# A change to a kernel

A Trainium2 kernel in Tile for eight cores. Each change is traced through the code before it is run; then its result is given, and at the end why.

## The inputs

From the reference program:

~~~python
kernel_name = 'mk_recurrent_d1_jaxref_r8_9edaf7'
_drawn_inputs = setup_float32
def setup_float32(seed: int=0):
    np.random.seed(seed)
    _w = jnp.asarray
    def _L0_attn_setup():
        import jax, jax.numpy as jnp
        import numpy as np
        import math
        B, S, D = (1, 256, 512)
        H, KV, HD = (32, 8, 128)
        GROUPS = H // KV
        SYS_LEN, IMG_LEN = (35, 72)
        ENH, SUP = (1.5, 0.5)
        ROPE_BASE = 10000.0
        def _rope_cos_sin(seq_len, dtype):
            inv_freq = 1.0 / ROPE_BASE ** (jnp.arange(0, HD, 2, dtype=jnp.float32) / HD)
            pos = jnp.arange(seq_len, dtype=jnp.float32)
            freqs = pos[:, None] * inv_freq[None, :]
            emb = jnp.concatenate([freqs, freqs], axis=-1)
            return (jnp.cos(emb).astype(dtype), jnp.sin(emb).astype(dtype))
        def _rotate_half(x):
            x1, x2 = (x[..., :HD // 2], x[..., HD // 2:])
            return jnp.concatenate([-x2, x1], axis=-1)
        key = jax.random.key(0)
        ks = jax.random.split(key, 5)
        scale = 0.02
        return {'hidden_states': jax.random.normal(ks[0], (B, S, D), dtype=jnp.float32), 'wq': jax.random.normal(ks[1], (H * HD, D), dtype=jnp.float32) * scale, 'wk': jax.random.normal(ks[2], (KV * HD, D), dtype=jnp.float32) * scale, 'wv': jax.random.normal(ks[3], (KV * HD, D), dtype=jnp.float32) * scale, 'wo': jax.random.normal(ks[4], (D, H * HD), dtype=jnp.float32) * scale}
    _L0_attn_in = _L0_attn_setup()
    def _L0_ffn_setup():
        import jax, jax.numpy as jnp
        import numpy as np
        LORA_SCALE = 16.0 / jnp.sqrt(16.0)
        TOP_K = 2
        key = jax.random.key(0)
        k1, k2, k3, k4 = jax.random.split(key, 4)
        B_, S, D, O, E, R = (4, 256, 512, 512, 4, 16)
        x = jax.random.normal(k1, (B_, S, D), dtype=jnp.float32)
        router_w = jax.random.normal(k2, (E, D), dtype=jnp.float32) * 0.02
        A = jax.random.normal(k3, (E, R, D), dtype=jnp.float32) * 0.02
        B = jax.random.normal(k4, (O,), dtype=jnp.float32)
        B = jax.random.normal(k4, (E, O, R), dtype=jnp.float32) * 0.02
        return {'x': x, 'router_w': router_w, 'A': A, 'B': B}
    _L0_ffn_in = _L0_ffn_setup()
    _d = {'L0_attn_hidden_states': _L0_attn_in['hidden_states'], 'L0_attn_wq': _L0_attn_in['wq'], 'L0_attn_wk': _L0_attn_in['wk'], 'L0_attn_wv': _L0_attn_in['wv'], 'L0_attn_wo': _L0_attn_in['wo'], 'L0_ffn_router_w': _L0_ffn_in['router_w'], 'L0_ffn_A': _L0_ffn_in['A'], 'L0_ffn_B': _L0_ffn_in['B']}
    _x0 = _d['L0_attn_hidden_states']
    _d['L0_attn_hidden_states'] = jax.random.normal(jax.random.fold_in(jax.random.key(0), 1), (8, 256, 512), dtype=_x0.dtype)
    del _x0
    return _d
def setup_float32(seed=0):
    import zlib
    import numpy as np
    out = dict(_drawn_inputs(seed))
    spreads = {}
    factors = {'L0_attn_wq': 8.0,
     'L0_attn_wk': 8.0,
     'L0_attn_wv': 8.0,
     'L0_attn_wo': 8.0,
     'L0_ffn_router_w': 8.0,
     'L0_ffn_A': 8.0,
     'L0_ffn_B': 8.0}
    for name, (base, spread) in spreads.items():
        noise = np.random.default_rng([zlib.crc32(name.encode()), seed]).standard_normal(out[name].shape)
        drawn = base * np.exp(spread * noise) if base else spread * noise
        out[name] = jnp.asarray(drawn.astype(out[name].dtype))
    for name, factor in factors.items():
        out[name] = (out[name] * factor).astype(out[name].dtype)
    return out
def setup_inputs():
    return {k: jnp.asarray(v).astype(jnp.bfloat16) for k, v in setup_float32(0).items()}
~~~

## The kernel

This version passes the check below.

~~~python
import numpy as np
from concourse import mybir
import concourse.bass as bass
from concourse import dve_ops
from concourse.libnrt import PhysicalAddress, get_dma_mask_from_physical, logical_to_physical_core_id
F32 = mybir.dt.float32
BF = mybir.dt.bfloat16
HF = mybir.dt.float16
ALU = mybir.AluOpType
ACT = mybir.ActivationFunctionType
AX = mybir.AxisListType
NG = 8
P = 128
ROWS = 107
NARM = 256
def input_shard_spec():
    return {"L0_attn_hidden_states": (("core_a", "core_b", "hbm"), None, None)}
def _tables():
    inv = 1.0 / 10000.0 ** (np.arange(0, 128, 2, dtype=np.float64) / 128)
    fr = np.arange(256, dtype=np.float64)[:, None] * inv[None]
    cos = np.concatenate([np.cos(fr), np.cos(fr)], -1).T
    sin = np.concatenate([np.sin(fr), -np.sin(fr)], -1).T
    ks = np.where(np.arange(256) < 35, 0.5, np.where(np.arange(256) < ROWS, 1.5, 1.0))
    ksb = np.broadcast_to(ks[None], (128, 256))
    a = np.concatenate([cos, sin, ksb], 1).astype(np.float16)
    q = np.arange(128)[:, None]
    k = np.arange(128)[None]
    tri = np.where(q >= k, 0.0, -1e30)
    mask = np.concatenate([np.zeros((128, 128)), tri], 1)
    sm = np.where(q >= ROWS, ks[None, :128], 1.0)
    e = np.arange(4)
    lo = np.broadcast_to((e[None, :] < e[:, None]).astype(np.float64).reshape(1, 16), (128, 16))
    b = np.concatenate([mask, sm, lo], 1).astype(np.float32)
    return np.ascontiguousarray(a), np.ascontiguousarray(b)
def kernel(tc, ins, outs):
    nc = tc.nc
    x = ins["L0_attn_hidden_states"]
    wq, wk, wv, wo = (ins["L0_attn_" + n] for n in ("wq", "wk", "wv", "wo"))
    rw, fA, fB = ins["L0_ffn_router_w"], ins["L0_ffn_A"], ins["L0_ffn_B"]
    out = outs[0]
    ta, tb = _tables()
    tabA = nc.inline_tensor(ta, name="tab_a")
    tabB = nc.inline_tensor(tb, name="tab_b")
    with tc.sbuf_pool(name="w", bufs=1) as wp, tc.sbuf_pool(name="act", bufs=2) as ap, \
            tc.psum_pool(name="acc", bufs=1) as pacc, tc.psum_pool(name="pp", bufs=2) as pp:
        GR = [(1, 2), (2, 4), (4, 6), (6, 8)]
        NB = [6, 10, 10, 10]
        R = [wp.tile([P, 8, n * 128], BF, name=f"R{p}") for p, n in enumerate(NB)]
        fin = wp.tile([P, 2, 8, 512], BF, name="fin")
        fz = fin[:].rearrange("p t r d -> p (t r d)")
        nc.gpsimd.memset(fz[:, 0:4096], 0.0)
        nc.vector.memset(fz[:, 4096:8192], 0.0)
        with tc.collective(replica_groups=[list(range(8))], shared_outs=[r[:] for r in R] + [fin[:, 0], fin[:, 1]], sems=6) as cc:
            xs = wp.tile([P, 2, 512], BF, name="xs")
            nc.sync.dma_start(out=xs[:], in_=x[0].rearrange("(j p) d -> p j d", p=P))
            pid = nc.sync.partition_id()
            wqg = wq.rearrange("(g r) d -> r g d", g=8)
            wog = wo.rearrange("r (g c) -> r g c", g=8)
            shq = wp.tile([P, 7, 256], BF, name="shq")
            sho = wp.tile([P, 7, 256], BF, name="sho")
            shk = wp.tile([P, 4, 128], BF, name="shk")
            shv = wp.tile([P, 4, 128], BF, name="shv")
            wk0 = wp.tile([P, 512], BF, name="wk0")
            wv0 = wp.tile([P, 512], BF, name="wv0")
            wq0 = wp.tile([P, 4, 512], BF, name="wq0")
            wo0 = wp.tile([P, 4, 512], BF, name="wo0")
            tA = wp.tile([P, 768], HF, name="tA")
            tB = wp.tile([P, 400], F32, name="tB")
            def share(eng, pid, lo, hi):
                hi_, lo_ = pid // 2, pid % 2
                eng.dma_start(out=shq[:, lo - 1:hi - 1], in_=wqg[bass.ds(hi_ * 128, 128), lo:hi, bass.ds(lo_ * 256, 256)])
                eng.dma_start(out=sho[:, lo - 1:hi - 1], in_=wog[bass.ds(hi_ * 128, 128), lo:hi, bass.ds(lo_ * 256, 256)])
                ck = (pid % 4) * 128
                for w_, s_ in ((wk, shk), (wv, shv)):
                    if lo == 1:
                        eng.dma_start(out=s_[:, 0], in_=w_[128:256, bass.ds(ck, 128)])
                    else:
                        w2 = w_[256:1024].rearrange("(q b r) d -> r b q d", b=2, r=128)
                        eng.dma_start(out=s_[:, 1:4], in_=w2[:, bass.ds(pid // 4, 1), :, bass.ds(ck, 128)].rearrange("r b q d -> r (b q) d"))
            nc.scalar.dma_start(out=wk0[:], in_=wk[0:128])
            nc.scalar.dma_start(out=wv0[:], in_=wv[0:128])
            wq0v = wq[0:512].rearrange("(h r) d -> r h d", h=4)
            nc.scalar.dma_start(out=wq0[:, 0:2], in_=wq0v[:, 0:2])
            nc.scalar.dma_start(out=wq0[:, 2:4], in_=wq0v[:, 2:4])
            nc.scalar.dma_start(out=tA[:], in_=tabA[:])
            share(nc.sync, pid, 1, 2)
            share(nc.sync, pid, 2, 8)
            nc.sync.dma_start(out=wo0[:], in_=wo[:, 0:512].rearrange("(o r) c -> r o c", o=4))
            nc.sync.dma_start(out=tB[:], in_=tabB[:])
            ar = wp.tile([68, 512], BF, name="ar")
            nc.sync.dma_start(out=ar[0:64], in_=fA.rearrange("e r d -> (e r) d"))
            nc.sync.dma_start(out=ar[64:68], in_=rw[:])
            bl = wp.tile([P, 16, 16], BF, name="bl")
            nc.sync.dma_start(out=bl[:], in_=fB.rearrange("e (o p) r -> p (e o) r", p=P))
            bn = wp.tile([P, 4, 4, 16], BF, name="bn")
            cosb = tA[:, 0:256].unsqueeze(1)
            sinb = tA[:, 256:512].unsqueeze(1)
            ksb = tA[:, 512:768]
            mask = tB[:, 0:256]
            smat = tB[:, 256:384]
            lowm = tB[:, 384:400]
            ident = wp.tile([P, P], BF, name="ident")
            nc.gpsimd.memset(ident[:], 0.0)
            nc.gpsimd.affine_select(out=ident[:], in_=ident[:], pattern=[[-1, P]], compare_op=ALU.not_equal, fill=1.0, base=0, channel_multiplier=1)
            identh = wp.tile([P, P], HF, name="identh")
            nc.vector.tensor_copy(identh[:], ident[:])
            mhalf = wp.tile([P, 2], F32, name="mhalf")
            nc.vector.memset(mhalf[:], -0.5)
            warm = wp.tile([P, 1], F32, name="warm")
            nc.scalar.activation(warm[:], mhalf[:, 0:1], ACT.Exp)
            st = wp.tile([P, 2, 6], F32, name="st")
            mv = wp.tile([P, 2, 2], F32, name="mv")
            rstd = wp.tile([P, 2], F32, name="rstd")
            xn = wp.tile([P, 2, 512], HF, name="xn")
            xT = wp.tile([P, 4, 256], HF, name="xT")
            def ln():
                for j in range(2):
                    nc.vector.bn_stats(st[:, j], xs[:, j])
                    nc.vector.bn_aggr(mv[:, j], st[:, j])
                nc.vector.tensor_scalar(out=rstd[:], in0=mv[:, :, 1], scalar1=1e-5, scalar2=None, op0=ALU.add)
                nc.gpsimd.tensor_tensor(rstd[:], rstd[:], mhalf[:], op=ALU.pow)
            def ln2():
                for j in range(2):
                    nc.vector.tensor_scalar(out=xn[:, j], in0=xs[:, j], scalar1=mv[:, j, 0:1], scalar2=rstd[:, j:j + 1], op0=ALU.subtract, op1=ALU.mult)
            def ln_t():
                xps = pp.tile([P, 4, 256], HF, tag="sc", name="xps")
                for j in range(2):
                    for i in range(4):
                        nc.tensor.transpose(xps[:, i, j * 128:(j + 1) * 128], xn[:, j, i * 128:(i + 1) * 128], identh[:])
                nc.vector.tensor_copy(xT[:], xps[:])
            def evac(eng, dst, src):
                if eng == "v":
                    nc.vector.tensor_copy(dst, src)
                else:
                    nc.scalar.copy(dst, src)
            def prep(p, lo_b, hi_b, tag, eng):
                lo, hi = GR[p]
                blocks = []
                for w_ in (shq, sho):
                    for g in range(lo, hi):
                        blocks += [w_[:, g - 1, 0:128], w_[:, g - 1, 128:256]]
                blocks += [shk[:, p], shv[:, p]]
                ps = pp.tile([P, (hi_b - lo_b) * 128], BF, tag=tag, name="wps")
                for i in range(lo_b, hi_b):
                    nc.tensor.transpose(ps[:, (i - lo_b) * 128:(i - lo_b + 1) * 128], blocks[i], ident[:])
                evac(eng, srcs[p][:, lo_b * 128:hi_b * 128], ps[:])
            def send(p):
                inc = cc.remote_dma_broadcast_einops(R[p][:], srcs[p][:], remote_sem=cc.sems[p], repeat="R p f -> S p R f")
                cc.wait_inc(cc.sems[p], inc, acquire=[R[p][:]])
            srcs = [wp.tile([P, n * 128], BF, name=f"src{p}") for p, n in enumerate(NB)]
            wkv0T = wp.tile([P, 8, 128], BF, name="wkv0T")
            wq0T = wp.tile([P, 4, 4, 128], BF, name="wq0T")
            wo0T = wp.tile([P, 4, 512], BF, name="wo0T")
            def own_kv(tag, eng):
                ps = pp.tile([P, 1024], BF, tag=tag, name="wps")
                for i in range(4):
                    nc.tensor.transpose(ps[:, i * 128:(i + 1) * 128], wk0[:, i * 128:(i + 1) * 128], ident[:])
                for i in range(4):
                    nc.tensor.transpose(ps[:, 512 + i * 128:512 + (i + 1) * 128], wv0[:, i * 128:(i + 1) * 128], ident[:])
                evac(eng, wkv0T[:].rearrange("p a b -> p (a b)"), ps[:])
            def own_q(hp, tag, eng):
                ps = pp.tile([P, 2, 4, 128], BF, tag=tag, name="wps")
                for hh in range(2):
                    for i in range(4):
                        nc.tensor.transpose(ps[:, hh, i], wq0[:, 2 * hp + hh, i * 128:(i + 1) * 128], ident[:])
                evac(eng, wq0T[:, 2 * hp:2 * hp + 2], ps[:])
            def own_o(hp, tag, eng):
                ps = pp.tile([P, 2, 512], BF, tag=tag, name="wps")
                for hh in range(2):
                    h = 2 * hp + hh
                    for o in range(4):
                        nc.tensor.transpose(ps[:, hh, o * 128:(o + 1) * 128], wo0[:, o, h * 128:(h + 1) * 128], ident[:])
                evac(eng, wo0T[:, 2 * hp:2 * hp + 2], ps[:])
            def loc(g):
                for p, (lo, hi) in enumerate(GR):
                    if lo <= g < hi:
                        return R[p], g - lo, hi - lo
            def wq_l(g, h, ki):
                if g == 0:
                    return wq0T[:, h, ki]
                r, gi, ng = loc(g)
                o = (2 * gi + ki % 2) * 128
                return r[:, 2 * h + ki // 2, o:o + 128]
            def wkv_l(g, ki, v):
                if g == 0:
                    return wkv0T[:, 4 * v + ki]
                r, gi, ng = loc(g)
                o = (4 * ng + v) * 128
                return r[:, 4 * gi + ki, o:o + 128]
            def wo_r(g, h):
                if g == 0:
                    return wo0T[:, h]
                r, gi, ng = loc(g)
                o = (2 * ng + 2 * gi + h % 2) * 128
                return r[:, bass.DynSlice(h // 2, 4, step=2), o:o + 128]
            s = [pacc.tile([P, 512], F32, name=f"s{t}") for t in range(2)]
            T = [dict() for _ in range(NG)]
            isq = -1.0 / np.sqrt(128.0)
            def proj_kv(g):
                d = T[g]
                raw = d["raw"] = ap.tile([P, 5, 256], HF, tag="raw", name="raw", bufs=2)
                v16 = d["v"] = ap.tile([P, 2, 128], HF, tag="v16", name="v16", bufs=4)
                kv = pp.tile([P, 512], F32, tag="pj", name="kv")
                for i in range(4):
                    nc.tensor.matmul(kv[:, 0:256], wkv_l(g, i, 0), xT[:, i], start=(i == 0), stop=(i == 3))
                for j in range(2):
                    for i in range(4):
                        nc.tensor.matmul(kv[:, 256 + j * 128:384 + j * 128], xT[:, i, j * 128:(j + 1) * 128], wkv_l(g, i, 1), start=(i == 0), stop=(i == 3))
                d["kv"] = kv
            def ev_kv(g):
                d = T[g]
                nc.scalar.copy(d["raw"][:, 0], d["kv"][:, 0:256])
                nc.scalar.copy(d["v"][:].rearrange("p a b -> p (a b)"), d["kv"][:, 256:512])
            def proj_q(g, hp):
                qp = T[g]["qp%d" % hp] = pp.tile([P, 2, 256], F32, tag="pj", name="qp")
                for hh in range(2):
                    for i in range(4):
                        nc.tensor.matmul(qp[:, hh], wq_l(g, 2 * hp + hh, i), xT[:, i], start=(i == 0), stop=(i == 3))
            def ev_q(g, hp):
                nc.scalar.copy(T[g]["raw"][:, 2 * hp + 1:2 * hp + 3], T[g]["qp%d" % hp][:])
            def rope_part(g, a, b, eng):
                d = T[g]
                raw = d["raw"]
                n = b - a
                if a == 0:
                    d["qk"] = ap.tile([P, 5, 256], HF, tag="qk", name="qk", bufs=3)
                    d["kp"] = ap.tile([P, 256], HF, tag="kp", name="kp", bufs=3)
                qk = d["qk"]
                t1 = ap.tile([P, n, 256], HF, tag="t1%d" % (n == 3), name="t1")
                t2 = ap.tile([P, n, 256], HF, tag="t2%d" % (n == 3), name="t2")
                nc.vector.tensor_tensor(t1[:], raw[:, a:b], cosb.to_broadcast([P, n, 256]), op=ALU.mult)
                nc.vector.tensor_tensor(t2[0:64], raw[64:128, a:b], sinb[64:128].to_broadcast([64, n, 256]), op=ALU.mult)
                nc.vector.tensor_tensor(t2[64:128], raw[0:64, a:b], sinb[0:64].to_broadcast([64, n, 256]), op=ALU.mult)
                eng.tensor_tensor(qk[:, a:b], t1[:], t2[:], op=ALU.add)
                if a == 0:
                    eng.tensor_tensor(d["kp"][:], qk[:, 0], ksb, op=ALU.mult)
            def rope(g, hp):
                rope_part(g, 0, 3, nc.gpsimd) if hp == 0 else rope_part(g, 3, 5, nc.gpsimd)
            def score0(g, tag="sc"):
                d = T[g]
                qk = d["qk"]
                d["mx"] = [ap.tile([P, 1], F32, tag=f"mx{i}", name=f"mx{i}", bufs=3) for i in range(8)]
                d["sums"] = ap.tile([P, 8], F32, tag="sums", name="sums", bufs=3)
                d["rinv"] = ap.tile([P, 8], F32, tag="rinv", name="rinv", bufs=3)
                d["pr"] = ap.tile([P, 4, 384], HF, tag="pr", name="pr", bufs=2)
                d["pn"] = ap.tile([P, 4, 384], HF, tag="pn", name="pn", bufs=2)
                d["sm"] = ap.tile([P, 4, 384], F32, tag="sm", name="sm", bufs=2)
                s0 = d["s0"] = pp.tile([P, 4, 128], F32, tag=tag, name="s0")
                for h in range(4):
                    nc.tensor.matmul(s0[:, h], qk[:, 1 + h, 0:128], qk[:, 0, 0:128], start=True, stop=True)
            def max0(g):
                d = T[g]
                s0 = d["s0"]
                nc.vector.tensor_tensor(s0[96:128, :, 0:ROWS], s0[96:128, :, 0:ROWS], smat[96:128, 0:ROWS].unsqueeze(1).to_broadcast([32, 4, ROWS]), op=ALU.mult)
                for h in range(4):
                    nc.vector.custom_op(dve_ops.TENSOR_TENSOR_REDUCE_ADD_MIN, out=d["sm"][:, h, 0:128], in0=s0[:, h], in1=mask[:, 128:256], s0=3e38, s1=isq, accum_out=d["mx"][h][:])
            def exp0(g, lo=0, hi=4):
                d = T[g]
                for h in range(lo, hi):
                    nc.scalar.activation(d["pr"][:, h, 0:128], d["sm"][:, h, 0:128], ACT.Exp, bias=d["mx"][h][:], scale=-1.0, accum_out=d["sums"][:, h:h + 1])
            def norm0(g, dve=False):
                d = T[g]
                nc.vector.reciprocal(d["rinv"][:, 0:4], d["sums"][:, 0:4])
                if dve:
                    for h in range(4):
                        nc.vector.tensor_scalar(out=d["pn"][:, h, 0:128], in0=d["pr"][:, h, 0:128], scalar1=d["rinv"][:, h:h + 1], scalar2=None, op0=ALU.mult)
                else:
                    nc.gpsimd.tensor_tensor(d["pn"][:, :, 0:128], d["pr"][:, :, 0:128], d["rinv"][:, 0:4].unsqueeze(2).to_broadcast([P, 4, 128]), op=ALU.mult)
            def score1(g, hp, tag="sc"):
                d = T[g]
                qk, kp = d["qk"], d["kp"]
                s1 = d["s1%d" % hp] = pp.tile([P, 2, 256], F32, tag=tag, name="s1")
                for hh in range(2):
                    nc.tensor.matmul(s1[:, hh], qk[:, 1 + 2 * hp + hh, 128:256], kp[:], start=True, stop=True)
            def max1(g, hp):
                d = T[g]
                s1 = d["s1%d" % hp]
                for hh in range(2):
                    h = 2 * hp + hh
                    nc.vector.custom_op(dve_ops.TENSOR_TENSOR_REDUCE_ADD_MIN, out=d["sm"][:, h, 128:384], in0=s1[:, hh], in1=mask, s0=3e38, s1=isq, accum_out=d["mx"][4 + h][:])
            def exp1(g, hp):
                d = T[g]
                for hh in range(2):
                    h = 2 * hp + hh
                    nc.scalar.activation(d["pr"][:, h, 128:384], d["sm"][:, h, 128:384], ACT.Exp, bias=d["mx"][4 + h][:], scale=-1.0, accum_out=d["sums"][:, 4 + h:5 + h])
            def norm1(g, hp, dve=False):
                d = T[g]
                a, b = 2 * hp, 2 * hp + 2
                nc.vector.reciprocal(d["rinv"][:, 4 + a:4 + b], d["sums"][:, 4 + a:4 + b])
                if dve:
                    for h in range(a, b):
                        nc.vector.tensor_scalar(out=d["pn"][:, h, 128:384], in0=d["pr"][:, h, 128:384], scalar1=d["rinv"][:, 4 + h:5 + h], scalar2=None, op0=ALU.mult)
                else:
                    nc.gpsimd.tensor_tensor(d["pn"][:, a:b, 128:384], d["pr"][:, a:b, 128:384], d["rinv"][:, 4 + a:4 + b].unsqueeze(2).to_broadcast([P, 2, 256]), op=ALU.mult)
            def pt_t(g, t, eng="v"):
                d = T[g]
                n = t + 1
                pt = d["pt"] = pp.tile([P, n, 4, 128], HF, tag="po", name="pt")
                for kt in range(n):
                    for h in range(4):
                        o = 0 if t == 0 else 128 + kt * 128
                        nc.tensor.transpose(pt[:, kt, h], d["pn"][:, h, o:o + 128], identh[:])
                pts = d["pts"] = ap.tile([P, n, 4, 128], HF, tag="pts" if t == 0 else "ptt", name="ptt", bufs=2 - t)
                evac(eng, pts[:], pt[:])
            def av_t(g, t):
                d = T[g]
                if "ob" not in d:
                    d["ob"] = ap.tile([P, 4, 256], HF, tag="ob", name="ob")
                ot = pp.tile([P, 4, 128], F32, tag="pj", name="ot")
                for kt in range(t + 1):
                    nc.tensor.matmul(ot[:], d["v"][:, kt], d["pts"][:, kt], start=(kt == 0), stop=(kt == t))
                nc.scalar.copy(d["ob"][:, :, t * 128:(t + 1) * 128], ot[:])
            def pt_(g, hp):
                d = T[g]
                pn = d["pn"]
                pt = d["pt"] = pp.tile([P, 2 * 384], HF, tag="po", name="pt")
                ptk0 = pt[:, 0:512].rearrange("p (h q) -> p h q", h=2)
                ptk1 = pt[:, 512:768].rearrange("p (h q) -> p h q", h=2)
                for hh in range(2):
                    h = 2 * hp + hh
                    nc.tensor.transpose(ptk0[:, hh, 0:128], pn[:, h, 0:128], identh[:])
                    nc.tensor.transpose(ptk0[:, hh, 128:256], pn[:, h, 128:256], identh[:])
                    nc.tensor.transpose(ptk1[:, hh], pn[:, h, 256:384], identh[:])
            def ev_pt(g, hp, eng="v"):
                d = T[g]
                pts = d["pts%d" % hp] = ap.tile([P, 2 * 384], HF, tag="pts", name="pts")
                evac(eng, pts[:], d["pt"][:])
            def av(g, hp):
                d = T[g]
                if hp == 0:
                    d["ob"] = ap.tile([P, 4, 256], HF, tag="ob", name="ob")
                pts, v16 = d["pts%d" % hp], d["v"]
                ot = d["ot"] = pp.tile([P, 2, 256], F32, tag="po", name="ot")
                nc.tensor.matmul(ot[:], v16[:, 0], pts[:, 0:512].rearrange("p (h q) -> p h q", h=2), start=True, stop=False)
                nc.tensor.matmul(ot[:, :, 128:256], v16[:, 1], pts[:, 512:768].rearrange("p (h q) -> p h q", h=2), start=False, stop=True)
            def ev_o(g, hp):
                nc.scalar.copy(T[g]["ob"][:, 2 * hp:2 * hp + 2], T[g]["ot"][:])
            def wout(g, hp, ts=(0, 1)):
                for h in (2 * hp, 2 * hp + 1):
                    for t in ts:
                        nc.tensor.matmul(s[t][:], T[g]["ob"][:, h, t * 128:(t + 1) * 128], wo_r(g, h), start=(g == 0 and h == 0), stop=(g == NG - 1 and h == 3))
            gsil = wp.tile([P, 2, 512], F32, name="gsil")
            arT = wp.tile([P, 4, 68], HF, name="arT")
            bT = wp.tile([64, 512], HF, name="bT")
            mid = wp.tile([P, 2, 68], F32, name="mid")
            ga = wp.tile([P, 2, 4, 4], F32, name="ga")
            gb = wp.tile([P, 2, 4, 4], F32, name="gb")
            rank = wp.tile([P, 2, 4], F32, name="rank")
            m1 = wp.tile([P, 2], F32, name="m1")
            ex = wp.tile([P, 2, 4], F32, name="ex")
            sm = wp.tile([P, 2], F32, name="sm")
            mg = wp.tile([P, 2, 64], HF, name="mg")
            mgT = wp.tile([64, 256], HF, name="mgT")
            def ffn_w():
                aps = pp.tile([P, 4, 68], BF, tag="pj", name="aps")
                for i in range(4):
                    nc.tensor.transpose(aps[:, i], ar[:, i * 128:(i + 1) * 128], ident[0:68, 0:68])
                nc.scalar.copy(arT[:], aps[:])
                bps = pp.tile([64, 512], BF, tag="sc", name="bps")
                for o in range(4):
                    nc.tensor.transpose(bps[:, o * 128:(o + 1) * 128], bn[:, o].rearrange("p e r -> p (e r)"), ident[:])
                nc.scalar.copy(bT[:], bps[:])
            def ffn_mid():
                mps = pp.tile([P, 2, 68], F32, tag="pj", name="mps")
                for t in range(2):
                    for i in range(4):
                        nc.tensor.matmul(mps[:, t], xT[:, i, t * 128:(t + 1) * 128], arT[:, i], start=(i == 0), stop=(i == 3))
                nc.scalar.copy(mid[:], mps[:])
            lg = mid[:, :, 64:68]
            tt = nc.vector.tensor_tensor
            gate = []
            for t in range(2):
                oth = mid[:, t, 64:68].unsqueeze(1).to_broadcast([P, 4, 4])
                me = mid[:, t, 64:68].unsqueeze(2).to_broadcast([P, 4, 4])
                gate.append(lambda t=t, oth=oth, me=me: tt(ga[:, t], oth, me, op=ALU.is_gt))
                gate.append(lambda t=t, oth=oth, me=me: tt(gb[:, t], oth, me, op=ALU.is_equal))
            gate.append(lambda: nc.vector.tensor_reduce(out=m1[:], in_=lg, axis=AX.X, op=ALU.max))
            gate.append(lambda: tt(gb[:], gb[:], lowm.rearrange("p (a b) -> p a b", a=4).unsqueeze(1).to_broadcast([P, 2, 4, 4]), op=ALU.mult))
            gate.append(lambda: tt(ex[:], lg, m1[:].unsqueeze(2).to_broadcast([P, 2, 4]), op=ALU.subtract))
            gate.append(lambda: tt(ga[:], ga[:], gb[:], op=ALU.add))
            gate.append(lambda: nc.scalar.activation(ex[:], ex[:], ACT.Exp))
            gate.append(lambda: nc.vector.tensor_reduce(out=rank[:], in_=ga[:], axis=AX.X, op=ALU.add))
            gate.append(lambda: nc.vector.scalar_tensor_tensor(ex[:], rank[:], 1.5, ex[:], op0=ALU.is_lt, op1=ALU.mult))
            gate.append(lambda: nc.vector.tensor_reduce(out=sm[:], in_=ex[:], axis=AX.X, op=ALU.add))
            gate.append(lambda: nc.vector.reciprocal(sm[:], sm[:]))
            gate.append(lambda: nc.vector.scalar_tensor_tensor(ex[:], ex[:], 2.0, sm[:].unsqueeze(2).to_broadcast([P, 2, 4]), op0=ALU.mult, op1=ALU.mult))
            for t in range(2):
                gate.append(lambda t=t: tt(mg[:, t].rearrange("p (e r) -> p e r", e=4), mid[:, t, 0:64].rearrange("p (e r) -> p e r", e=4), ex[:, t].unsqueeze(2).to_broadcast([P, 4, 16]), op=ALU.mult))
            def fill(n=1):
                for _ in range(n):
                    if gate:
                        gate.pop(0)()
            def ffn_g():
                gps = pp.tile([64, 256], HF, tag="pj", name="gps")
                for t in range(2):
                    nc.tensor.transpose(gps[:, t * 128:(t + 1) * 128], mg[:, t], identh[:])
                nc.scalar.copy(mgT[:], gps[:])
            def ffn_d(t):
                dp = pp.tile([P, 512], F32, tag="pj", name="dp")
                nc.tensor.matmul(dp[:], mgT[:, t * 128:(t + 1) * 128], bT[:], start=True, stop=True)
                nc.scalar.activation(gsil[:, t], dp[:], ACT.Tanh)
                nc.vector.scalar_tensor_tensor(gsil[:, t], gsil[:, t], 1.0, dp[:], op0=ALU.add, op1=ALU.mult)
            res = wp.tile([P, 2, 512], BF, name="res")
            def finish(t):
                nc.vector.tensor_tensor(gsil[:, t], s[t][:], gsil[:, t], op=ALU.mult)
                nc.vector.tensor_tensor(res[:, t], gsil[:, t], xs[:, t], op=ALU.add)
            def gather():
                for arm in tc.SwitchCoreId([mybir.EngineType.Pool], n=NARM):
                    rank = arm.logical % 8
                    chip = arm.logical - rank
                    me = arm.pa.phys
                    to = [logical_to_physical_core_id(chip + r, arm.node_id_4, trn_type="TRN2") for r in range(8)]
                    dst = PhysicalAddress.from_phys(to[0])
                    mask = get_dma_mask_from_physical(me, to[0])
                    total = sum(bin(get_dma_mask_from_physical(f, to[0])).count("1") for f in to)
                    for t in range(2):
                        cc.remote_dma(fin[:, t, rank], res[:, t], remote_sem=cc.sems[4 + t], pid=dst.pnc, routing_id=dst.rid, dma_engine_mask=mask)
                    if rank == 0:
                        for t in range(2):
                            cc.wait_inc(cc.sems[4 + t], total, acquire=[fin[:, t]])
            E = mybir.EngineType
            with tc.manual_schedule(engines={E.PE, E.Activation, E.DVE, E.Pool}):
                ln()
                own_kv("pj", "s")
                own_q(0, "sc", "s")
                ln2()
                ln_t()
                own_q(1, "pj", "s")
                prep(0, 0, 6, "po", "v")
                send(0)
                proj_kv(0)
                ev_kv(0)
                rope_part(0, 0, 1, nc.vector)
                proj_q(0, 0)
                ev_q(0, 0)
                rope_part(0, 1, 3, nc.vector)
                proj_q(0, 1)
                ev_q(0, 1)
                rope_part(0, 3, 5, nc.vector)
                prep(1, 0, 5, "po", "s")
                prep(1, 5, 10, "po", "s")
                send(1)
                own_o(0, "pj", "s")
                prep(2, 0, 5, "sc", "s")
                score0(0)
                max0(0)
                exp0(0)
                score1(0, 0)
                max1(0, 0)
                exp1(0, 0)
                prep(2, 5, 10, "po", "v")
                send(2)
                norm0(0)
                own_o(1, "po", "v")
                score1(0, 1)
                norm1(0, 0)
                max1(0, 1)
                exp1(0, 1)
                prep(3, 0, 5, "po", "v")
                prep(3, 5, 10, "po", "v")
                norm1(0, 1)
                nc.gpsimd.tensor_copy(bn[:], bl[:].rearrange("p (e o) r -> p o e r", e=4))
                send(3)
                proj_kv(1)
                ev_kv(1)
                pt_(0, 0)
                ev_pt(0, 0)
                proj_q(1, 0)
                ev_q(1, 0)
                pt_(0, 1)
                ev_pt(0, 1)
                rope(1, 0)
                proj_q(1, 1)
                ev_q(1, 1)
                av(0, 0)
                ev_o(0, 0)
                rope(1, 1)
                av(0, 1)
                ev_o(0, 1)
                wout(0, 0)
                ffn_w()
                wout(0, 1)
                ffn_mid()
                fill(4)
                score0(1)
                max0(1)
                exp0(1)
                score1(1, 0)
                max1(1, 0)
                proj_kv(2)
                ev_kv(2)
                exp1(1, 0)
                norm0(1)
                proj_q(2, 0)
                ev_q(2, 0)
                score1(1, 1)
                max1(1, 1)
                norm1(1, 0)
                exp1(1, 1)
                rope(2, 0)
                fill(1)
                proj_q(2, 1)
                ev_q(2, 1)
                rope_part(2, 3, 5, nc.vector)
                norm1(1, 1)
                fill(2)
                proj_kv(3)
                ev_kv(3)
                proj_q(3, 0)
                ev_q(3, 0)
                fill(2)
                rope(3, 0)
                proj_q(3, 1)
                ev_q(3, 1)
                for g in range(2, 6):
                    j = g + 2
                    score0(g)
                    max0(g)
                    score1(g, 0)
                    pt_(g - 1, 0)
                    ev_pt(g - 1, 0)
                    max1(g, 0)
                    exp0(g, 0, 2)
                    proj_kv(j)
                    ev_kv(j)
                    exp0(g, 2, 4)
                    proj_q(j, 0)
                    av(g - 1, 0)
                    ev_o(g - 1, 0)
                    exp1(g, 0)
                    ev_q(j, 0)
                    score1(g, 1)
                    rope(g + 1, 1)
                    norm0(g)
                    fill(2)
                    pt_(g - 1, 1)
                    ev_pt(g - 1, 1)
                    max1(g, 1)
                    wout(g - 1, 0)
                    norm1(g, 0)
                    fill(1)
                    av(g - 1, 1)
                    ev_o(g - 1, 1)
                    exp1(g, 1)
                    if g == 5:
                        norm1(g, 1)
                    rope(j, 0)
                    proj_q(j, 1)
                    ev_q(j, 1)
                    if g < 5:
                        norm1(g, 1)
                    wout(g - 1, 1)
                    if g == 3:
                        fill(99)
                        ffn_g()
                        ffn_d(0)
                    if g == 4:
                        ffn_d(1)
                score0(6)
                max0(6)
                score1(6, 0)
                pt_(5, 0)
                ev_pt(5, 0, "s")
                exp0(6)
                max1(6, 0)
                score1(6, 1, "pj")
                rope_part(7, 3, 5, nc.vector)
                av(5, 0)
                ev_o(5, 0)
                exp1(6, 0)
                norm0(6)
                pt_(5, 1)
                ev_pt(5, 1)
                max1(6, 1)
                score0(7)
                max0(7)
                av(5, 1)
                ev_o(5, 1)
                wout(5, 0)
                score1(7, 0, "pj")
                score1(7, 1)
                exp1(6, 1)
                norm1(6, 0)
                pt_t(6, 0)
                wout(5, 1)
                exp0(7)
                max1(7, 0)
                av_t(6, 0)
                norm1(6, 1)
                exp1(7, 0)
                max1(7, 1)
                norm0(7, True)
                wout(6, 0, (0,))
                wout(6, 1, (0,))
                pt_t(7, 0)
                pt_t(6, 1)
                exp1(7, 1)
                av_t(7, 0)
                av_t(6, 1)
                norm1(7, 0)
                norm1(7, 1, True)
                wout(7, 0, (0,))
                wout(7, 1, (0,))
                finish(0)
                pt_t(7, 1)
                wout(6, 0, (1,))
                wout(6, 1, (1,))
                av_t(7, 1)
                wout(7, 0, (1,))
                wout(7, 1, (1,))
                finish(1)
                gather()
        oo = out.rearrange("b (t p) d -> t p b d", p=P)
        for t in range(2):
            nc.sync.dma_start(out=oo[t], in_=fin[:, t])
~~~

## The check

Each version is built for the chip and then run in the instruction-level simulator with its race detector on. The run must end, and the outputs must be finite and agree with the reference within bounds. A version can fail by a data race, a semaphore race, a deadlock, NaN or inf, wrong values, a read of memory that it has not written, or a refusal by the build. The simulator fills memory that was never written with NaN and refuses most reads of bytes that still belong to an earlier tile. Tile gives a tile its slot at its first write; tiles of one tag take their slots in the order in which the code first writes them, while other ready work may be reordered; a deadlock over slots is found when the kernel is built.

## Change 1, to the kernel above

~~~diff
--- before.py
+++ after.py
@@ -51,48 +51,58 @@
         nc.gpsimd.memset(fz[:, 0:4096], 0.0)
         nc.vector.memset(fz[:, 4096:8192], 0.0)
         with tc.collective(replica_groups=[list(range(8))], shared_outs=[r[:] for r in R] + [fin[:, 0], fin[:, 1]], sems=6) as cc:
+            ep_cm = tc.sbuf_pool(name="early", bufs=1)
+            ep = ep_cm.__enter__()
             xs = wp.tile([P, 2, 512], BF, name="xs")
             nc.sync.dma_start(out=xs[:], in_=x[0].rearrange("(j p) d -> p j d", p=P))
             pid = nc.sync.partition_id()
             wqg = wq.rearrange("(g r) d -> r g d", g=8)
             wog = wo.rearrange("r (g c) -> r g c", g=8)
-            shq = wp.tile([P, 7, 256], BF, name="shq")
-            sho = wp.tile([P, 7, 256], BF, name="sho")
-            shk = wp.tile([P, 4, 128], BF, name="shk")
-            shv = wp.tile([P, 4, 128], BF, name="shv")
-            wk0 = wp.tile([P, 512], BF, name="wk0")
-            wv0 = wp.tile([P, 512], BF, name="wv0")
-            wq0 = wp.tile([P, 4, 512], BF, name="wq0")
-            wo0 = wp.tile([P, 4, 512], BF, name="wo0")
+            shq = ep.tile([P, 7, 256], BF, name="shq")
+            sho = ep.tile([P, 7, 256], BF, name="sho")
+            shk = ep.tile([P, 4, 128], BF, name="shk")
+            shv = ep.tile([P, 4, 128], BF, name="shv")
+            wk0 = ep.tile([P, 512], BF, name="wk0")
+            wv0 = ep.tile([P, 512], BF, name="wv0")
+            wq0 = ep.tile([P, 4, 512], BF, name="wq0")
+            wo0 = ep.tile([P, 4, 512], BF, name="wo0")
             tA = wp.tile([P, 768], HF, name="tA")
             tB = wp.tile([P, 400], F32, name="tB")
-            def share(eng, pid, lo, hi):
-                hi_, lo_ = pid // 2, pid % 2
-                eng.dma_start(out=shq[:, lo - 1:hi - 1], in_=wqg[bass.ds(hi_ * 128, 128), lo:hi, bass.ds(lo_ * 256, 256)])
-                eng.dma_start(out=sho[:, lo - 1:hi - 1], in_=wog[bass.ds(hi_ * 128, 128), lo:hi, bass.ds(lo_ * 256, 256)])
-                ck = (pid % 4) * 128
+            hi_, lo_, qd_, pr_ = pid // 2, pid % 2, pid % 4, pid // 4
+            sq, so, sk, sp2 = hi_ * 128, lo_ * 256, qd_ * 128, pr_ * 128
+            def share(p):
+                lo, hi = GR[p]
+                nc.sync.dma_start(out=shq[:, lo - 1:hi - 1], in_=wqg[bass.ds(sq, 128), lo:hi, bass.ds(so, 256)])
+                nc.sync.dma_start(out=sho[:, lo - 1:hi - 1], in_=wog[bass.ds(sq, 128), lo:hi, bass.ds(so, 256)])
                 for w_, s_ in ((wk, shk), (wv, shv)):
-                    if lo == 1:
-                        eng.dma_start(out=s_[:, 0], in_=w_[128:256, bass.ds(ck, 128)])
+                    if p == 0:
+                        nc.sync.dma_start(out=s_[:, 0], in_=w_[128:256, bass.ds(sk, 128)])
                     else:
-                        w2 = w_[256:1024].rearrange("(q b r) d -> r b q d", b=2, r=128)
-                        eng.dma_start(out=s_[:, 1:4], in_=w2[:, bass.ds(pid // 4, 1), :, bass.ds(ck, 128)].rearrange("r b q d -> r (b q) d"))
+                        nc.sync.dma_start(out=s_[:, p], in_=w_[bass.ds(sp2 + lo * 128, 128), bass.ds(sk, 128)])
             nc.scalar.dma_start(out=wk0[:], in_=wk[0:128])
             nc.scalar.dma_start(out=wv0[:], in_=wv[0:128])
             wq0v = wq[0:512].rearrange("(h r) d -> r h d", h=4)
             nc.scalar.dma_start(out=wq0[:, 0:2], in_=wq0v[:, 0:2])
             nc.scalar.dma_start(out=wq0[:, 2:4], in_=wq0v[:, 2:4])
             nc.scalar.dma_start(out=tA[:], in_=tabA[:])
-            share(nc.sync, pid, 1, 2)
-            share(nc.sync, pid, 2, 8)
-            nc.sync.dma_start(out=wo0[:], in_=wo[:, 0:512].rearrange("(o r) c -> r o c", o=4))
+            share(0)
+            share(1)
             nc.sync.dma_start(out=tB[:], in_=tabB[:])
+            share(2)
             ar = wp.tile([68, 512], BF, name="ar")
-            nc.sync.dma_start(out=ar[0:64], in_=fA.rearrange("e r d -> (e r) d"))
-            nc.sync.dma_start(out=ar[64:68], in_=rw[:])
             bl = wp.tile([P, 16, 16], BF, name="bl")
-            nc.sync.dma_start(out=bl[:], in_=fB.rearrange("e (o p) r -> p (e o) r", p=P))
             bn = wp.tile([P, 4, 4, 16], BF, name="bn")
+            def gate_load(tile_ap):
+                nc.gpsimd.memset(tile_ap, 0.0)
+            def load_wo0():
+                gate_load(wo0[0:1, 0, 0:2])
+                nc.sync.dma_start(out=wo0[:], in_=wo[:, 0:512].rearrange("(o r) c -> r o c", o=4))
+            def load_rest():
+                gate_load(shq[0:1, 5, 0:2])
+                share(3)
+                nc.sync.dma_start(out=ar[0:64], in_=fA.rearrange("e r d -> (e r) d"))
+                nc.sync.dma_start(out=ar[64:68], in_=rw[:])
+                nc.sync.dma_start(out=bl[:], in_=fB.rearrange("e (o p) r -> p (e o) r", p=P))
             cosb = tA[:, 0:256].unsqueeze(1)
             sinb = tA[:, 256:512].unsqueeze(1)
             ksb = tA[:, 512:768]
@@ -147,7 +157,7 @@
             def send(p):
                 inc = cc.remote_dma_broadcast_einops(R[p][:], srcs[p][:], remote_sem=cc.sems[p], repeat="R p f -> S p R f")
                 cc.wait_inc(cc.sems[p], inc, acquire=[R[p][:]])
-            srcs = [wp.tile([P, n * 128], BF, name=f"src{p}") for p, n in enumerate(NB)]
+            srcs = [(ep if p < 3 else wp).tile([P, n * 128], BF, name=f"src{p}") for p, n in enumerate(NB)]
             wkv0T = wp.tile([P, 8, 128], BF, name="wkv0T")
             wq0T = wp.tile([P, 4, 4, 128], BF, name="wq0T")
             wo0T = wp.tile([P, 4, 512], BF, name="wo0T")
@@ -304,12 +314,13 @@
                 evac(eng, pts[:], pt[:])
             def av_t(g, t):
                 d = T[g]
-                if "ob" not in d:
-                    d["ob"] = ap.tile([P, 4, 256], HF, tag="ob", name="ob")
+                obt(g)
                 ot = pp.tile([P, 4, 128], F32, tag="pj", name="ot")
                 for kt in range(t + 1):
                     nc.tensor.matmul(ot[:], d["v"][:, kt], d["pts"][:, kt], start=(kt == 0), stop=(kt == t))
                 nc.scalar.copy(d["ob"][:, :, t * 128:(t + 1) * 128], ot[:])
+                push(g, 0, (t,))
+                push(g, 1, (t,))
             def pt_(g, hp):
                 d = T[g]
                 pn = d["pn"]
@@ -327,18 +338,35 @@
                 evac(eng, pts[:], d["pt"][:])
             def av(g, hp):
                 d = T[g]
-                if hp == 0:
-                    d["ob"] = ap.tile([P, 4, 256], HF, tag="ob", name="ob")
+                obt(g)
                 pts, v16 = d["pts%d" % hp], d["v"]
                 ot = d["ot"] = pp.tile([P, 2, 256], F32, tag="po", name="ot")
                 nc.tensor.matmul(ot[:], v16[:, 0], pts[:, 0:512].rearrange("p (h q) -> p h q", h=2), start=True, stop=False)
                 nc.tensor.matmul(ot[:, :, 128:256], v16[:, 1], pts[:, 512:768].rearrange("p (h q) -> p h q", h=2), start=False, stop=True)
             def ev_o(g, hp):
                 nc.scalar.copy(T[g]["ob"][:, 2 * hp:2 * hp + 2], T[g]["ot"][:])
-            def wout(g, hp, ts=(0, 1)):
-                for h in (2 * hp, 2 * hp + 1):
-                    for t in ts:
-                        nc.tensor.matmul(s[t][:], T[g]["ob"][:, h, t * 128:(t + 1) * 128], wo_r(g, h), start=(g == 0 and h == 0), stop=(g == NG - 1 and h == 3))
+                push(g, hp)
+            done = [0, 0]
+            back = []
+            def w(n, ts=(0, 1)):
+                for _ in range(n):
+                    it = next((i for i in back if i[2] in ts), None)
+                    if it is None:
+                        return
+                    back.remove(it)
+                    g, h, t = it
+                    nc.tensor.matmul(s[t][:], T[g]["ob"][:, h, t * 128:(t + 1) * 128], wo_r(g, h), start=(done[t] == 0), stop=(done[t] == 4 * NG - 1))
+                    done[t] += 1
+            def push(g, hp, ts=(0, 1)):
+                back.extend((g, h, t) for h in (2 * hp, 2 * hp + 1) for t in ts)
+            def obt(g):
+                if "ob" not in T[g]:
+                    if g < 2:
+                        T[g]["ob"] = ap.tile([P, 4, 256], HF, tag="ob", name="ob")
+                    else:
+                        T[g]["ob"] = late["lp"].tile([P, 4, 256], HF, tag="obl", name="obl", bufs=6)
+                return T[g]["ob"]
+            late = {}
             gsil = wp.tile([P, 2, 512], F32, name="gsil")
             arT = wp.tile([P, 4, 68], HF, name="arT")
             bT = wp.tile([64, 512], HF, name="bT")
@@ -428,6 +456,7 @@
                 own_q(1, "pj", "s")
                 prep(0, 0, 6, "po", "v")
                 send(0)
+                load_wo0()
                 proj_kv(0)
                 ev_kv(0)
                 rope_part(0, 0, 1, nc.vector)
@@ -440,53 +469,47 @@
                 prep(1, 0, 5, "po", "s")
                 prep(1, 5, 10, "po", "s")
                 send(1)
-                own_o(0, "pj", "s")
-                prep(2, 0, 5, "sc", "s")
+                prep(2, 0, 5, "pj", "s")
+                prep(2, 5, 10, "po", "s")
+                send(2)
+                load_rest()
                 score0(0)
                 max0(0)
                 exp0(0)
                 score1(0, 0)
                 max1(0, 0)
+                proj_kv(1)
                 exp1(0, 0)
-                prep(2, 5, 10, "po", "v")
-                send(2)
+                ev_kv(1)
                 norm0(0)
-                own_o(1, "po", "v")
                 score1(0, 1)
+                max1(0, 1)
+                proj_q(1, 0)
+                ev_q(1, 0)
                 norm1(0, 0)
-                max1(0, 1)
                 exp1(0, 1)
-                prep(3, 0, 5, "po", "v")
-                prep(3, 5, 10, "po", "v")
+                rope_part(1, 0, 3, nc.gpsimd)
+                proj_q(1, 1)
+                ev_q(1, 1)
                 norm1(0, 1)
-                nc.gpsimd.tensor_copy(bn[:], bl[:].rearrange("p (e o) r -> p o e r", e=4))
-                send(3)
-                proj_kv(1)
-                ev_kv(1)
+                rope_part(1, 3, 5, nc.vector)
+                own_o(0, "po", "s")
                 pt_(0, 0)
                 ev_pt(0, 0)
-                proj_q(1, 0)
-                ev_q(1, 0)
+                own_o(1, "pj", "v")
+                av(0, 0)
+                ev_o(0, 0)
                 pt_(0, 1)
                 ev_pt(0, 1)
-                rope(1, 0)
-                proj_q(1, 1)
-                ev_q(1, 1)
-                av(0, 0)
-                ev_o(0, 0)
-                rope(1, 1)
+                w(4)
+                score0(1)
+                max0(1)
                 av(0, 1)
                 ev_o(0, 1)
-                wout(0, 0)
-                ffn_w()
-                wout(0, 1)
-                ffn_mid()
-                fill(4)
-                score0(1)
-                max0(1)
                 exp0(1)
                 score1(1, 0)
                 max1(1, 0)
+                w(4)
                 proj_kv(2)
                 ev_kv(2)
                 exp1(1, 0)
@@ -498,17 +521,14 @@
                 norm1(1, 0)
                 exp1(1, 1)
                 rope(2, 0)
-                fill(1)
                 proj_q(2, 1)
                 ev_q(2, 1)
                 rope_part(2, 3, 5, nc.vector)
                 norm1(1, 1)
-                fill(2)
                 proj_kv(3)
                 ev_kv(3)
                 proj_q(3, 0)
                 ev_q(3, 0)
-                fill(2)
                 rope(3, 0)
                 proj_q(3, 1)
                 ev_q(3, 1)
@@ -536,7 +556,7 @@
                     pt_(g - 1, 1)
                     ev_pt(g - 1, 1)
                     max1(g, 1)
-                    wout(g - 1, 0)
+                    w(4)
                     norm1(g, 0)
                     fill(1)
                     av(g - 1, 1)
@@ -549,12 +569,21 @@
                     ev_q(j, 1)
                     if g < 5:
                         norm1(g, 1)
-                    wout(g - 1, 1)
-                    if g == 3:
+                    if g == 2:
+                        prep(3, 0, 5, "po", "s")
+                        prep(3, 5, 10, "po", "v")
+                        nc.gpsimd.tensor_copy(bn[:], bl[:].rearrange("p (e o) r -> p o e r", e=4))
+                        send(3)
+                        ffn_w()
+                        ffn_mid()
+                        ep_cm.__exit__(None, None, None)
+                        lp_cm = tc.sbuf_pool(name="late", bufs=1, reuse_waits="tile")
+                        late["lp"] = lp_cm.__enter__()
+                    if g == 4:
                         fill(99)
                         ffn_g()
                         ffn_d(0)
-                    if g == 4:
+                    if g == 5:
                         ffn_d(1)
                 score0(6)
                 max0(6)
@@ -565,6 +594,7 @@
                 max1(6, 0)
                 score1(6, 1, "pj")
                 rope_part(7, 3, 5, nc.vector)
+                w(4)
                 av(5, 0)
                 ev_o(5, 0)
                 exp1(6, 0)
@@ -572,17 +602,18 @@
                 pt_(5, 1)
                 ev_pt(5, 1)
                 max1(6, 1)
+                w(4)
                 score0(7)
                 max0(7)
                 av(5, 1)
                 ev_o(5, 1)
-                wout(5, 0)
+                w(4, (0,))
                 score1(7, 0, "pj")
                 score1(7, 1)
                 exp1(6, 1)
                 norm1(6, 0)
                 pt_t(6, 0)
-                wout(5, 1)
+                w(4, (0,))
                 exp0(7)
                 max1(7, 0)
                 av_t(6, 0)
@@ -590,8 +621,7 @@
                 exp1(7, 0)
                 max1(7, 1)
                 norm0(7, True)
-                wout(6, 0, (0,))
-                wout(6, 1, (0,))
+                w(8, (0,))
                 pt_t(7, 0)
                 pt_t(6, 1)
                 exp1(7, 1)
@@ -599,17 +629,15 @@
                 av_t(6, 1)
                 norm1(7, 0)
                 norm1(7, 1, True)
-                wout(7, 0, (0,))
-                wout(7, 1, (0,))
+                w(99, (0,))
                 finish(0)
                 pt_t(7, 1)
-                wout(6, 0, (1,))
-                wout(6, 1, (1,))
+                w(99)
                 av_t(7, 1)
-                wout(7, 0, (1,))
-                wout(7, 1, (1,))
+                w(99)
                 finish(1)
                 gather()
+            lp_cm.__exit__(None, None, None)
         oo = out.rearrange("b (t p) d -> t p b d", p=P)
         for t in range(2):
             nc.sync.dma_start(out=oo[t], in_=fin[:, t])
~~~

### Trace

1. The diff, in order.
   - A pool "early" is entered inside the collective. shq, sho, shk, shv, wk0, wv0, wq0, wo0 and src0..src2 move to it.
   - `share` now takes a group p, and its dynamic row and column offsets are formed from pid.
   - The loads of wo0, share(3), ar and bl now stand later in the code, after Pool memsets of two elements (`gate_load`).
   - `wout` becomes a list `back` with `push` and `w`. ob for g ≥ 2 comes from a pool "late", tag "obl", bufs=6.
   - The head of the schedule is reordered. prep(2) uses tags pj and po, and proj_kv(1) moves up.
   - `ffn_w()`, `ffn_mid()` and `fill(4)` leave the head, as do the later fill(1), fill(2) and fill(2).
   - In the loop, prep(3), send(3), ffn_w, ffn_mid and the pool change go to the end of g == 2. fill(99) goes to g == 4 and ffn_d(1) to g == 5.
   - The tail uses `w` with counts.

2. New share offsets. The old rows for shk[:,1:4] were 256 + q*256 + (pid//4)*128. The new row is `sp2 + lo * 128` with lo = 2, 4, 6 for p = 1, 2, 3, so pid 5 gives 384, 640, 896. The old formula gives the same with q = 0, 1, 2. The last row is 128 + 768 + 127 = 1023, inside 1024. shq slices are 0:1, 1:3, 3:5 and 5:7, which prep reads as g-1. All seven are written once share(3) is done.

3. Gated loads. `gate_load(shq[0:1, 5, 0:2])` writes bytes that share(3) then overwrites with `shq[:, 5:7]`, so the DMA follows the memset by a write-after-write edge. Pool reaches that memset after send(2), which needs share(0..2) only. Could the gate form a circle? load_wo0 sits after send(0), and own_o(0) comes much later. No load that send(0) needs depends on a gate. A bf16 memset in SBUF from GpSimd is legal.

4. The `back` queue, run by hand.
   - ev_o(0,0) pushes 4 and w(4) takes 4. ev_o(0,1) pushes 4 and w(4) takes 4.
   - Loop g=2: push 4 (group 1), take 4, push 4, which leaves 4.
   - g=3: 4+4-4+4 = 8. g=4: 12. g=5: 16, being groups 3 and 4.
   - Tail: w(4) leaves 12, push gives 16, w(4) leaves 12, push gives 16. w(4,(0,)) takes group 4 for t=0, and the next takes group 5 for t=0.
   - av_t(6,0) pushes four and w(8,(0,)) takes only those, so done[0] = 28. After av_t(7,0), w(99,(0,)) runs done[0] from 28 to 31, and the last has stop true.
   - For t=1, groups 4..6 bring done[1] from 16 to 28, and group 7 ends at 31.
   - Each s[t] gets 32 matmuls with one start and one stop. finish(0) and finish(1) follow theirs.

5. PSUM slots in the new head, two per tag.
   - pj: prep(2,0,5) takes the slot of qp(0,0), already copied by ev_q. proj_kv(1) takes that of qp(0,1). proj_q(1,0) takes that of prep(2,0,5), proj_q(1,1) that of kv(1), and own_o(1) that of qp(1,0). Each evacuation is written earlier.
   - po: prep(2,5,10), own_o(0), pt(0,0), ot(0,0), pt(0,1), ot(0,1). If the slots come free in this order, ot(0,0) takes that of own_o(0), pt(0,1) that of pt(0,0), ot(0,1) that of ot(0,0); the evacuations that free them (own_o(0)'s ACT copy, ev_pt(0,0), ev_o(0,0)) are each written earlier.
   - sc: score0(1) takes the slot of score1(0,0), freed by max1(0,0).
   - End of g=2: prep(3,0,5) needs ev_pt(1,1), prep(3,5,10) needs ev_o(1,1), and bps needs max1(2,0). All come before.
   No cycle shows in these orders.

6. Late pool. Six obl tiles of 2048 bytes make 12288 bytes. The early tiles amount to 26112 bytes, so late is smaller than what it replaces. Groups 2..7 use six slots, so no slot is reused. The first use is av(2,0) at g=3, after `late["lp"]` is set at the end of g=2; av(1,·) in g=2 takes the "g < 2" branch. Do old readers of shq or src2 stay ordered before the ob writes? `reuse_waits="tile"` names such waits, but its workings are not in the printed lines, so nothing is concluded from it.

7. The gate list. Its entries 0..3 are `tt(ga[:, t], oth, me, op=ALU.is_gt)` and `tt(gb[:, t], oth, me, op=ALU.is_equal)`, where oth and me are views of `mid[:, t, 64:68]`. The only writer of mid is `nc.scalar.copy(mid[:], mps[:])` in ffn_mid. Who pops the list first now? The head fills are removed. Inside the loop, `fill(2)` after `norm0(g)` is an unchanged line. So is `fill(1)` after `norm1(g, 0)`. Neither has a condition on g.

8. Loop trip g=2 by hand. At `fill(2)` the list holds all 16 entries. Entries 0 and 1 are emitted on DVE and read mid[:, 0, 64:68]. At `fill(1)` entry 2 is emitted and reads mid[:, 1, 64:68]. Only afterwards, at the end of the same trip under `if g == 2:`, does `ffn_mid()` emit the first write of mid. Before, ffn_mid stood in the head, followed by fill(4), so the order was write then read. Now the reads precede the write in program order.

9. Could anything put the write first? The gate lambdas run when popped, so their trace position is g=2. DVE is in `manual_schedule`, so its order is as written. A dependency from an earlier read to a later write only makes the write wait. mid is a bufs=1 tile of pool "w" with no memset or other writer. The reads therefore meet bytes that no instruction wrote, on every core and every schedule.

10. The rest of the gate: g=3 pops three more, and fill(99) at g == 4 empties the list before ffn_g and ffn_d(0). Those follow ffn_mid. ffn_d(1) at g == 5 precedes finish(1). Only trip g=2 is wrong.

11. Weighing. The share offsets, queue counts and PSUM slots close. The reuse by the late pool stays open on unseen behaviour and would be met only at g=3, later than trip g=2. The read of mid in `fill(2)` and `fill(1)` at g=2 is certain. It would be met as a read of a tile never written; the NaN that fills such memory is a consequence (is_gt and is_equal would also give wrong ranks), and a build complaint about the tile having no slot yet is the lesser alternative. The forecast is a failure by a read of unwritten memory.

Verdict before the run: it reads memory that it has not written, or goes out of bounds (chance of passing: 3 in 100).

### Result

The version read memory that it had not written, or went out of bounds.

~~~text
concourse.bass_interp.WorkerFailure: Worker process crashed during simulation: 1 (exit code 1), 2 (exit code 1), 3 (exit code 1), 4 (exit code 1), 5 (exit code 1), 6 (exit code 1), 7 (exit code 1), 8 (exit code 1)
Worker 1 raised RuntimeError: Attempt to read data for sbuf tensor mid_182 (id: 44) accessed memory that's uninitialized
(The other workers' errors are in this exception's `raised`, and on stderr.)
~~~

## Trying a fix

Steps 7 to 9 already found this fault. The message's `mid` is the tile that `ffn_mid` alone writes, at the end of trip g == 2. `fill(2)` and `fill(1)` read it earlier in that trip, on all eight workers. The repair must hold both fills back until g == 3, which keeps the moved FFN work in place.

~~~diff
--- before.py
+++ after.py
@@ -553,5 +553,5 @@
                     rope(g + 1, 1)
                     norm0(g)
-                    fill(2)
+                    fill(2 if g > 2 else 0)
                     pt_(g - 1, 1)
                     ev_pt(g - 1, 1)
@@ -559,5 +559,5 @@
                     w(4)
                     norm1(g, 0)
-                    fill(1)
+                    fill(1 if g > 2 else 0)
                     av(g - 1, 1)
                     ev_o(g - 1, 1)
~~~

The first gate entry is now emitted at g == 3, after the copy into mid. Trip g == 3 takes three of the 16 entries, g == 4 takes three more, and `fill(99)` takes the other ten before `ffn_g`. No tile or slot is added. The risk is a fault hidden so far: the simulation may not have reached the late pool's reuse of bytes of shq or src2, which the printed lines do not settle. A pass is more likely than not. Chance of passing: 76 in 100.

The patched version passed the check.

The run confirms that the build and the race detector accept the order, the late pool included; the patched version was not run on a chip. The patch cures the fault: every gate entry now follows `ffn_mid()`. It gives up only the gate pops of trip g=2, where no valid mid exists. A test inside `fill()` for a written mid should serve too. Neither hunk was tested alone.

## Why change 1 failed

The stated check says that a version can fail by a read of memory that it has not written, as these DVE reads of `mid` did; and in Tile a read emitted before the write gets no dependency on it. In the kernel before the change, `ffn_mid()` stood in the head directly before `fill(4)`, so the same lambdas came after the copy.

A chip would likely be harmed (not run): ga and gb for t=0 and ga for t=1 would be computed from stale bytes and never recomputed, so the expert ranks could be wrong.

The trace in hindsight. The forecast was right and the cause is the real one. Steps 7 to 9 decided it. Recounted: 16 gate entries, three popped at g=2, the `back` counts 4, 8, 12, 16, `done` at 28 and 31, and 26112 against 12288 bytes all hold. Step 6 left the workings of `reuse_waits="tile"` open; the patched version keeps that pool line and passes the check, which settles that doubt for the simulator only.

To carry over. When a change moves the call that first writes a tile, list every deferred closure that reads the tile and find the first place that pops it, including unchanged unconditional pops in a loop's earliest trip.
